# A change to a kernel

A Trainium2 kernel in raw Bass. Each change is traced through the code before it is run; then its result is given, and at the end why.

## The inputs

From the reference program:

~~~python
kernel_name = 'mk_vit_tower_cls_d2_tok_img512_r4_780754'
~~~

The reference program's inputs, by name, type and shape:

~~~text
x: float32 [16, 1, 128, 128]
cls_tok: float32 [1, 1, 128]
L0_tok_W1_w: float32 [128, 256]
L0_tok_W1_b: float32 [128]
L0_tok_W1_sw: float32 [128, 256]
L0_tok_W1_sb: float32 [128]
L0_tok_W2_w: float32 [128, 256]
L0_tok_W2_b: float32 [128]
L0_tok_W2_sw: float32 [128, 256]
L0_tok_W2_sb: float32 [128]
L0_tok_W3_w: float32 [128, 128]
L0_tok_W3_b: float32 [128]
L0_tok_eps_in1: float32 [256]
L0_tok_eps_out1: float32 [128]
L0_tok_eps_in2: float32 [256]
L0_tok_eps_out2: float32 [128]
L0_attn_w: float32 [511]
L0_attn_uv_w: float32 [128, 640]
L0_attn_o_w: float32 [256, 128]
L0_attn_gamma: float32 [2, 128]
L0_attn_beta: float32 [2, 128]
L0_attn_g: float32 []
L0_attn_res_scale: float32 [128]
L0_ffn_Wq: float32 [512, 128]
L0_ffn_bq: float32 [512]
L0_ffn_ln_g: float32 [64]
L0_ffn_ln_b: float32 [64]
L0_ffn_keys0: float32 [64, 32]
L0_ffn_keys1: float32 [64, 32]
L0_ffn_expert_down: float32 [4096, 128]
L0_ffn_expert_up: float32 [4096, 128]
L1_attn_Wq: float32 [128, 128]
L1_attn_Wk: float32 [128, 128]
L1_attn_Wv: float32 [128, 128]
L1_attn_Wo: float32 [128, 128]
L1_attn_W1: float32 [512, 128]
L1_attn_b1: float32 [512]
L1_attn_W2: float32 [128, 512]
L1_attn_b2: float32 [128]
L1_attn_g1: float32 [128]
L1_attn_be1: float32 [128]
L1_attn_g2: float32 [128]
L1_attn_be2: float32 [128]
L1_ffn_Wr: float32 [128, 8]
L1_ffn_br: float32 [8]
L1_ffn_W1: float32 [8, 128, 512]
L1_ffn_b1: float32 [8, 512]
L1_ffn_W2: float32 [8, 512, 128]
L1_ffn_b2: float32 [8, 128]
~~~

## The kernel

This version passes the check below. Parts that the changes do not touch are left out, as marked.

~~~python
from contextlib import ExitStack
import numpy as np
import concourse.bass as bass
from concourse import mybir
F32 = mybir.dt.float32
BF16 = mybir.dt.bfloat16
U32 = mybir.dt.uint32
F32R = mybir.dt.float32r
ALU = mybir.AluOpType
ACT = mybir.ActivationFunctionType
AX = mybir.AxisListType
P = 128
IMAGES = 16
PATCHES = 64
SEQ = PATCHES + 1
T = IMAGES * SEQ
Q = T // 4
HALF = 2 * Q
EIGHTH = Q // 2
NORMS = 320
CHUNK = IMAGES * PATCHES // 4
TILE = 104
NT = T // TILE
HEADS = 8
KEYS = 64
TOP = 16
LISTS = 2 * HEADS
DVE_A = 2
ACT_B = 7
ACT_EARLY = 5
DVE_B = 31
ROW_LEN = [TOP // (r + 1) for r in range(TOP)]
ROW_AT = [sum(ROW_LEN[:r]) for r in range(TOP)]
CAND = sum(ROW_LEN)
PAIR = 2 * CAND
PAIRS = HEADS // 2
QUAD = 4
GROUPS = TILE // QUAD
PER_BANK = 9
EA, EB = 4, 32
PARTS = 3
HD = 16
EXPERTS = 8
BIG = -1e30
ROUND = 12582912.0
COLS = {}
# ... lines 47 to 51 left out
NCOLS = sum(n for _, n in COLS.values())
LOADS = {
# ... lines 54 to 64 left out
def build(nc, I, y):
    with ExitStack() as ctx:
        start = {}
        def sb(name, shape, dt=F32):
            start[name] = -(-nc.sbuf_base // 32) * 32
            return ctx.enter_context(nc.sbuf_tensor(name, shape, dt))
        def rounded(name, place, at, *shape):
            return nc.alloc_sbuf_tensor_at(name, [P, *shape], F32R, offset=start[place] + 4 * at)
        def view(arena, at, *shape):
            n = int(np.prod(shape))
            names = " ".join("abcd"[:len(shape)])
            v = arena[:, at:at + n]
            if len(shape) == 1:
                return v
            return v.rearrange(f"p ({names}) -> p {names}", **dict(zip("abcd", shape)))
        sems = {}
        def sem(name):
            if name not in sems:
                sems[name] = ctx.enter_context(nc.semaphore(name))
            return sems[name]
        PS = ctx.enter_context(nc.psum_tensor("PS", [P, 8 * 512], F32))
        B = PS[:, :].rearrange("p (b n) -> p b n", b=8)
        L = {}
# ... lines 88 to 90 left out
        cols = L["cols"]
        def col(name, k=0):
            at = COLS[name][0] + k
            return cols[:, at:at + 1]
# ... lines 95 to 97 left out
        qln = view(arena1, 0, 4, T)
# ... lines 99 to 107 left out
        sq2 = view(arena2, 0, 4, T)
# ... lines 109 to 122 left out
        arena5 = sb("arena5", [P, IMAGES * HEADS * (HD + 1)])
# ... lines 124 to 144 left out
        inv = sb("inv", [P, Q])
# ... lines 146 to 207 left out
        def hold(eng, semaphore, value):
            eng.wait_ge(semaphore, value)
            eng.sem_inc(sem("held"), 1)
        def loaded(eng, name):
            eng.wait_ge(sem("in_" + group_of[name]), 16 * len(LOADS[group_of[name]]))
        def images(ap, n):
            return ap.rearrange("p (i s) -> p i s", i=n)
        def high_part(dve, out, x):
            return dve.tensor_copy(out, x)
        def halves(ap, hf):
            return ap[:, hf * HALF:(hf + 1) * HALF].rearrange("p (q n) -> p q n", q=2)
        def banks(first):
            return B[:, first:first + 2, 0:Q]
        def spread(pe, stat, x, at, n, bank):
            for q in range(4):
                last = pe.matmul(B[32 * q:32 * q + 32, bank, 0:n], L[stat][:, :], x[:, at + q * n:at + (q + 1) * n],
                                 start=True, stop=True)
            return last
        def gathered(pe, x, n, bank):
            for q in range(4):
                at = q * n % Q
                last = pe.matmul(B[:, bank + q * n // Q, at:at + n], L["back"][:, q, :], x, start=True, stop=True)
            return last
        def quarter(ap, c):
            return ap[:, c * Q:(c + 1) * Q]
        def ln_centre(pe, c, x):
            pe.matmul(B[:, 2 * c, 0:Q], L["centre"][:, :], quarter(x, c), start=True, stop=True) \
              .then_inc(sem("ln_centred"), 1)
        def ln_variance(pe, n, c):
            pe.wait_ge(sem("ln_squared"), 4 * n + c + 1)
            spread(pe, "mean", sq, c * Q, SEQ, 2 * c + 1).then_inc(sem("ln_variance"), 1)
        def ln_back(pe, n, c):
            pe.wait_ge(sem("ln_inverse"), 4 * n + c + 1)
            gathered(pe, inv[:, c * SEQ:(c + 1) * SEQ], SEQ, 2 * c + 1).then_inc(sem("ln_rstd"), 1)
        def ln_tensor(pe, n, x, ready, count):
            for c in range(4):
                pe.wait_ge(sem(ready), count(c))
                ln_centre(pe, c, x)
            for c in range(4):
                ln_variance(pe, n, c)
            for c in range(4):
                ln_back(pe, n, c)
        def ln_square(act, n, c):
            act.wait_ge(sem("ln_centred"), 4 * n + c + 1)
            act.activation(quarter(sq, c), B[:, 2 * c, 0:Q], ACT.Square).then_inc(sem("ln_squared"), 1)
        def ln_deviation(act, n, c):
            act.wait_ge(sem("ln_variance"), 4 * n + c + 1)
            act.activation(dev[:, c * SEQ:(c + 1) * SEQ], B[:, 2 * c + 1, 0:SEQ], ACT.Sqrt, bias=col("eps")) \
               .then_inc(sem("ln_std"), 1)
        def ln_scalar(act, n):
            warm(act, ACT.Sqrt, n)
            for c in range(4):
                ln_square(act, n, c)
            for c in range(4):
                ln_deviation(act, n, c)
        def ln_copy(dve, n, c, out):
            dve.wait_ge(sem("ln_squared"), 4 * n + c + 1)
            dve.tensor_copy(quarter(out, c), B[:, 2 * c, 0:Q]).then_inc(sem("ln_out"), 1)
        def ln_invert(dve, n, c):
            dve.wait_ge(sem("ln_std"), 4 * n + c + 1)
            dve.reciprocal(inv[:, c * SEQ:(c + 1) * SEQ], dev[:, c * SEQ:(c + 1) * SEQ]).then_inc(sem("ln_inverse"), 1)
        def ln_scale(dve, n, c, out):
            dve.wait_ge(sem("ln_rstd"), 4 * n + c + 1)
            dve.wait_ge(sem("ln_out"), 4 * n + c + 1)
            dve.tensor_tensor(quarter(out, c), quarter(out, c), B[:, 2 * c + 1, 0:Q], ALU.mult) \
               .then_inc(sem("ln_done"), 1)
        def ln_vector(dve, n, out):
            for c in range(4):
                ln_copy(dve, n, c, out)
            for c in range(4):
                ln_invert(dve, n, c)
            for c in range(4):
                ln_scale(dve, n, c, out)
        def warm(act, func, k):
            act.activation(warmed[:, k:k + 1], col("eps"), func)
        LN_GAU, LN_KEYS, LN_BLOCK, LN_POST1, LN_POST2, LN_MOE = range(6)
        @block.sync
        def _(sp):
            for name in group_of:
                if name == "mw1":
                    sp.wait_ge(sem("pk_scattered"), NT)
                sp.dma_start(L[name][tuple(slice(None) for _ in I[name].shape)], I[name]).then_inc(sem("in_" + group_of[name]), 16)
            sp.wait_ge(sem("out_ready"), 4)
            sp.dma_start(y, h[:, :]).then_inc(sem("out_stored"), 16)
            sp.wait_ge(sem("out_stored"), 16)
        @block.gpsimd
        def _(pool):
# ... lines 295 to 301 left out
            def onehot_weights(first=0):
                for a in range(first, EA):
                    last = pool.tensor_tensor(
                        aw[:, a].rearrange("p q c t -> p q (c t)"),
                        ah[:, a].rearrange("p c t -> p (c t)").unsqueeze(1).to_broadcast([PAIR, PARTS, PAIRS * TILE]),
                        xt[:, 0:PARTS * PAIRS, :].rearrange("p (q c) t -> p q (c t)", q=PARTS), ALU.mult)
                last.then_inc(sem("pk_aw"), 1)
            def scaled_values(i):
                hold(pool, sem("pk_index"), i + 1)
                pool.tensor_tensor(vi[:, 0], vi[:, 0], rn[:, bass.ds(i * LISTS, LISTS)].unsqueeze(2)
                                   .to_broadcast([TILE, LISTS, TOP]), ALU.mult).then_inc(sem("pk_values"), 1)
            def onehots(i):
                hold(pool, sem("pk_ab"), i * 3 + 3)
                for b in range(DVE_B, EB):
                    last = pool.tensor_scalar(bt[:, :, :, b, :], eb.rearrange("p (c j g) -> p c j g", c=PAIRS, j=QUAD),
                                              float(b), None, ALU.is_equal)
                last.then_inc(sem("pk_bt_pool"), 1)
            def weight_parts(i):
                parts = x4b[:, :, :].rearrange("p k (h c) -> p k h c", h=HEADS)
                hold(pool, sem("pk_sum"), i * 2 + 2)
                pool.tensor_tensor(wn[:, :, :], wu[:, :, :], wr[:, :].unsqueeze(2).to_broadcast([TILE, HEADS, CAND]),
                                   ALU.mult).then_inc(sem("pk_weights"), 1)
                hold(pool, sem("pk_part0"), i + 1)
                pool.tensor_tensor(rem[:, :, :], wn[:, :, :], parts[:, 0], ALU.subtract).then_inc(sem("pk_rem"), 1)
                hold(pool, sem("pk_part1"), i + 1)
                pool.tensor_tensor(parts[:, 2], rem[:, :, :], parts[:, 1], ALU.subtract).then_inc(sem("pk_part2"), 1)
            def pool_tile(i, prev):
                scaled_values(i)
                if prev:
                    pool.wait_ge(sem("pk_ah"), i)
                    onehot_weights()
                    onehots(i - 1)
                weight_parts(i)
# ... lines 335 to 339 left out
            onehot_weights(DVE_A)
            def rotated(hf):
                for k, out in ((0, qr), (1, kr1)):
                    pool.wait_ge(sem("rot_parts"), 4 * hf + 2 * k + 2)
                    pool.tensor_tensor(out[:, hf * HALF:(hf + 1) * HALF], rot[:, k, 0], rot[:, k, 1], ALU.add) \
                        .then_inc(sem("rot_done"), 1)
            def head_keys(i, u):
                pool.tensor_copy(qb[:, u, :], qr[:, bass.ds(i * SEQ, SEQ)]).then_inc(sem("at_operands"), 1)
                pool.tensor_tensor(
                    km[:, u, :, :], kr1[:, bass.ds(i * SEQ, SEQ)].unsqueeze(1).to_broadcast([P, HEADS, SEQ]),
                    L["headmask"][:, :].unsqueeze(2).to_broadcast([P, HEADS, SEQ]), ALU.mult) \
                    .then_inc(sem("at_operands"), 1)
# ... lines 352 to 380 left out
        def _(act):
# ... lines 382 to 390 left out
            for c in range(4):
                act.wait_ge(sem("tok_linear"), 2 * c + 2)
                act.activation(gexp[:, c, :], B[:, c, 0:CHUNK], ACT.Exp, bias=bn[:, 0:1]).then_inc(sem("tok_exp"), 1)
            ln_scalar(act, LN_GAU)
            for c in range(4):
                act.wait_ge(sem("ln_done"), 4 * LN_GAU + c + 1)
                act.activation(quarter(sq, c), quarter(xn, c), ACT.Square).then_inc(sem("l2_squared"), 1)
            for c in range(4):
                act.wait_ge(sem("l2_sum"), c + 1)
# ... lines 400 to 415 left out
            def gau_relu(c):
                act.wait_ge(sem("gau_biased"), c + 1)
                act.activation(relu[:, c % 2], biased[:, c % 2], ACT.Relu, scale=float(1.0 / np.sqrt(np.float32(P)))) \
                   .then_inc(sem("gau_relu"), 1)
            for c in range(0, 4, 2):
                gau_silu(c)
                gau_silu(c + 1)
                gau_relu(c)
                gau_relu(c + 1)
            ln_scalar(act, LN_KEYS)
            def queries(i):
                act.activation(qt[:, :, :], qln[:, :, bass.ds(i * TILE, TILE)], ACT.Copy).then_inc(sem("pk_qt"), 1)
            def squares(m):
                act.wait_ge(sem("q_centred"), m + 1)
                act.activation(halves(sq, m % 2), banks(2 * (m % 2)), ACT.Square, bias=bqc[:, m // 2:m // 2 + 1]) \
                   .then_inc(sem("q_squared"), 1)
            def deviation(m):
                act.wait_ge(sem("q_variance"), m + 1)
                act.activation(dev[:, m % 2 * EIGHTH:(m % 2 + 1) * EIGHTH], B[:, 4 + 2 * (m % 2), 0:EIGHTH], ACT.Sqrt, bias=col("eps")) \
                   .then_inc(sem("q_std"), 1)
            def affine(m):
                hf = m % 2
                act.wait_ge(sem("q_z"), m + 1)
                for out, func in ((qln, ACT.Identity), (sq2, ACT.Square)):
                    act.activation(out[:, m // 2, hf * HALF:(hf + 1) * HALF], z[:, hf, :], func,
                                   bias=col("lnb"), scale=col("lng")).then_inc(sem("q_ln"), 1)
            squares(0)
            deviation(0)
            for m in range(8):
                if m + 1 < 8:
                    squares(m + 1)
                if m:
                    affine(m - 1)
                if m + 1 < 8:
                    deviation(m + 1)
            act.wait_ge(sem("q_ln"), 14)
            queries(0)
            affine(7)
            def scores_out(i):
                act.wait_ge(sem("pk_scores"), i + 1)
                act.activation(s1[:, :, :].rearrange("p l e -> p (l e)"), PS[0:TILE, 0:LISTS * KEYS], ACT.Copy) \
                   .then_inc(sem("pk_s1"), 1)
            def indices_out(i):
                act.wait_ge(sem("pk_index"), i + 1)
                act.activation(vi[:, 1].rearrange("p l r -> p (l r)"), iu[:, :, :].rearrange("p l r -> p (l r)"),
                               ACT.Copy).then_inc(sem("pk_indices"), 1)
            def transposed_out(i):
                for k in range(2):
                    act.wait_ge(sem("pk_turned"), i * 2 + k + 1)
                    act.activation(xt[:, 8 * k:8 * k + 8, :].rearrange("p k t -> p (k t)"),
                                   PS[0:PAIR, (2 + k) * 512:(3 + k) * 512].bitcast(BF16)[:, 0:8 * TILE], ACT.Copy) \
                       .then_inc(sem("pk_xt"), 1)
            def softmax_terms(i):
                act.wait_ge(sem("pk_mneg"), i + 1)
                for k in range(HEADS):
                    last = act.activation(ex[:, k, :], cc[:, k, :], ACT.Exp, bias=mneg[:, k:k + 1])
                last.then_inc(sem("pk_exp"), 1)
                act.wait_ge(sem("pk_m"), i * 3 + 3)
                for k in range(HEADS):
                    last = act.activation(me[:, k, :], mm[:, k, :], ACT.Exp, bias=mneg[:, k:k + 1],
                                          accum_out=wz[:, k:k + 1])
                last.then_inc(sem("pk_total"), 1)
            def expert_out(i):
                act.wait_ge(sem("pk_cand"), i * 7 + 7)
                act.activation(x4b[:, PARTS, :], cc[:, HEADS:, :].rearrange("p h c -> p (h c)"), ACT.Copy) \
                   .then_inc(sem("pk_expert"), 1)
            def weight_parts(i):
                act.wait_ge(sem("pk_weights"), i + 1)
                act.activation(x4b[:, 0, :], wn[:, :, :].rearrange("p h c -> p (h c)"), ACT.Copy) \
                   .then_inc(sem("pk_part0"), 1)
                act.wait_ge(sem("pk_rem"), i + 1)
                act.activation(x4b[:, 1, :], rem[:, :, :].rearrange("p h c -> p (h c)"), ACT.Copy) \
                   .then_inc(sem("pk_part1"), 1)
            def b_onehots(i, first, end):
                act.wait_ge(sem("pk_ab"), i * 3 + 3)
                at = COLS["minus"][0]
                for b in range(first, end):
                    last = act.activation(far[:, b, :], eb[:, :], ACT.Abs, bias=cols[0:PAIR, at + b:at + b + 1])
                last.then_inc(sem("pk_far"), 1)
                act.wait_ge(sem("pk_far"), i * 2 + (1 if first == 0 else 2))
                for b in range(first, end):
                    last = act.activation(bt[:, :, :, b, :], far[:, b, :].rearrange("p (c j g) -> p c j g", c=PAIRS, j=QUAD),
                                          ACT.Relu, scale=-1.0, bias=1.0)
                last.then_inc(sem("pk_bt_act"), 1)
            def act_tile(i, prev, more):
                if not prev:
                    indices_out(i)
                if more:
                    act.wait_ge(sem("pk_scores"), i + 1)
                    queries(i + 1)
                if prev:
                    transposed_out(i - 1)
                if more:
                    act.wait_ge(sem("pk_lists"), i + 1)
                    scores_out(i + 1)
                if prev:
                    indices_out(i)
                    b_onehots(i - 1, 0, ACT_EARLY)
                softmax_terms(i)
                if prev:
                    b_onehots(i - 1, ACT_EARLY, ACT_B)
                expert_out(i)
                weight_parts(i)
            scores_out(0)
            act.wait_ge(sem("q_norm2"), 8)
            n = NT // 2 * LISTS
            for hf in range(2):
                act.activation(qn[:, hf * n:(hf + 1) * n], B[0:TILE, 7 - 2 * hf, NORMS:NORMS + n], ACT.Sqrt) \
                   .then_inc(sem("q_norm"), 1)
            for t in range(NT):
                act.wait_ge(sem("pk_inner"), t + 1)
                for j in range(QUAD):
                    r = slice(EB * j, EB * (j + 1))
                    src = B[r, 4 + t % 4, 0:EA * TILE].rearrange("p (a j g) -> p a j g", a=EA, j=QUAD)[:, :, j, :]
                    last = act.activation(gelu[r, :, t * GROUPS:(t + 1) * GROUPS], src, ACT.Gelu)
                last.then_inc(sem("pk_gelu"), 1)
            warm(act, ACT.Exp, 0)
            act_tile(0, False, True)
            with act.Fori(1, NT - 1) as i:
                act_tile(i, True, True)
            act_tile(NT - 1, True, False)
            transposed_out(NT - 1)
            b_onehots(NT - 1, 0, ACT_EARLY)
            warm(act, ACT.Sqrt, LN_BLOCK)
            for c in range(2):
                ln_square(act, LN_BLOCK, c)
            for c in range(2):
                ln_deviation(act, LN_BLOCK, c)
            for c in range(2, 4):
                ln_square(act, LN_BLOCK, c)
            for c in range(2, 4):
                ln_deviation(act, LN_BLOCK, c)
            for g in range(4):
                act.wait_ge(sem("at_v"), g + 1)
                act.activation(vaug[:, 4 * g:4 * g + 4, :, 0:HD],
# ... lines 551 to 554 left out
            def exps(i, u):
                act.wait_ge(sem("at_dif"), i + 1)
                act.activation(pe_[:, u, :, :], sd[:, u, :, :], ACT.Exp, scale=float(HD) ** -0.5) \
                   .then_inc(sem("at_exp"), 1)
            def probs_out(i, u):
                act.wait_ge(sem("at_turned"), i + 1)
                act.activation(pt[:, u, :, :].rearrange("p (b h) n -> p b (h n)", b=2),
                               B[0:SEQ, 4:6, 0:4 * SEQ], ACT.Copy).then_inc(sem("at_pt"), 1)
            def context_out(i):
                act.wait_ge(sem("at_cturned"), i + 1)
                act.activation(ct[:, bass.ds(i * SEQ, SEQ)], B[:, 7, 0:SEQ], ACT.Copy).then_inc(sem("at_ct"), 1)
# ... lines 566 to 577 left out
            for c in range(4):
                act.wait_ge(sem("ln_done"), 4 * LN_POST1 + c + 1)
                act.activation(quarter(x4, c), quarter(x2, c), ACT.Identity, bias=col("be1"), scale=col("g1")) \
                   .then_inc(sem("post1"), 1)
            for hf in range(2):
                for k in range(4):
                    act.wait_ge(sem("ff_up"), 4 * hf + k + 1)
                    act.activation(hid[:, k, :].rearrange("p (q n) -> p q n", q=2), banks(2 * (k % 2)), ACT.Relu,
                                   bias=col("b1", k)).then_inc(sem("ff_hid"), 1)
            ln_scalar(act, LN_POST2)
            for c in range(4):
                act.wait_ge(sem("ln_done"), 4 * LN_POST2 + c + 1)
                act.activation(quarter(x4, c), quarter(x2, c), ACT.Identity, bias=col("be2"), scale=col("g2")) \
                   .then_inc(sem("post2"), 1)
            ln_scalar(act, LN_MOE)
# ... lines 593 to 595 left out
            for k in range(2):
                act.wait_ge(sem("moe_turned"), k + 1)
                act.activation(mt[:, k * HALF:(k + 1) * HALF],
                               B[0:PARTS * EXPERTS, 6 + k, 0:Q].bitcast(BF16), ACT.Copy).then_inc(sem("moe_mt"), 1)
            act.sem_inc(sem("moe_mb"), 2)
            with act.Fori(0, 4) as c:
                for e in range(EXPERTS):
                    act.wait_ge(sem("moe_down"), c * 8 + e + 1)
                    for k in range(4):
                        act.wait_ge(sem("moe_up"), c * 32 + 4 * e + k + 1)
                        act.activation(mhid[:, e % 2, k, :], B[:, k, 0:Q], ACT.Relu, bias=col("mb1", 4 * e + k)) \
                           .then_inc(sem("moe_hid"), 1)
                    act.wait_ge(sem("moe_tmp"), c * 8 + e + 1)
# ... lines 609 to 611 left out
        def _(pe):
# ... lines 613 to 639 left out
            for c in range(4):
                pe.wait_ge(sem("l2_steps"), 2 * c + 2)
                gathered(pe, inv[:, c * SEQ:(c + 1) * SEQ], SEQ, 2 * c + 1).then_inc(sem("l2_inverse"), 1)
            def gau_in(c):
                k = 4 * (c % 2)
# ... lines 645 to 659 left out
            def gau_scores(c):
                k = 4 * (c % 2)
                pe.wait_ge(sem("gau_qk"), 2 * c + 2)
                for m in range(4):
                    last = pe.matmul(B[0:SEQ, k + 2, m * SEQ:(m + 1) * SEQ], kg[:, c % 2, m * SEQ:(m + 1) * SEQ],
                                     qg[:, c % 2, m * SEQ:(m + 1) * SEQ], start=True, stop=True)
                last.then_inc(sem("gau_scores"), 1)
            def gau_mix(c):
                u, k = c % 2, 4 * (c % 2)
                pe.wait_ge(sem("gau_kernel"), c + 1)
                pe.wait_ge(sem("gau_vtok"), 2 * c + 2)
                for blk in range(2):
                    for m in range(4):
                        last = pe.matmul(B[:, k + (1, 3)[blk], m * SEQ:(m + 1) * SEQ],
                                         vtok[:, u, m, blk * P:(blk + 1) * P], kern[:, u, m, :], start=True, stop=True)
                    last.then_inc(sem("gau_mixed"), 1)
            def gau_project(c):
                u, k = c % 2, 4 * (c % 2)
                pe.wait_ge(sem("gau_uo"), 2 * c + 2)
                for blk in range(2):
                    last = pe.matmul(B[:, k + 2, 0:Q], L["ow"][:, blk, :], uo[:, u, blk, :],
                                     start=(blk == 0), stop=(blk == 1))
                last.then_inc(sem("gau_out"), 1)
# ... lines 683 to 695 left out
            loaded(pe, "mean64")
            def q_centre(m):
                if m >= 2:
                    pe.wait_ge(sem("q_shifted"), m - 1)
                for q in range(2):
                    at = (2 * (m % 2) + q) * Q
                    last = pe.matmul(B[:, 2 * (m % 2) + q, 0:Q], wqc[:, m // 2, :], x2[:, at:at + Q],
                                     start=True, stop=True)
                last.then_inc(sem("q_centred"), 1)
            def q_variance(m):
                pe.wait_ge(sem("q_squared"), m + 1)
                if m >= 2:
                    pe.wait_ge(sem("q_z"), m - 1)
                spread(pe, "mean64", sq, m % 2 * HALF, EIGHTH, 4 + 2 * (m % 2)).then_inc(sem("q_variance"), 1)
            loaded(pe, "blk32")
            def q_norms(m):
                pe.wait_ge(sem("q_ln"), 2 * m + 2)
                k, hf = m // 2, m % 2
                for t in range(NT // 2):
                    at = NORMS + t * LISTS + 4 * k
                    token = hf * HALF + t * TILE
                    last = pe.matmul(B[0:TILE, 7 - 2 * hf, at:at + 4], sq2[:, k, token:token + TILE],
                                     L["blk32"][:, :], start=True, stop=True)
                last.then_inc(sem("q_norm2"), 1)
            pe.wait_ge(sem("ln_done"), 4 * LN_KEYS + 2)
            q_centre(0)
            pe.wait_ge(sem("ln_done"), 4 * LN_KEYS + 4)
            q_centre(1)
            q_variance(0)
            for m in range(8):
                if m + 1 < 8:
                    q_variance(m + 1)
                if 2 <= m < 7:
                    q_norms(m - 2)
                if m + 2 < 8:
                    q_centre(m + 2)
                pe.wait_ge(sem("q_inverse"), m + 1)
                gathered(pe, inv[:, m % 2 * EIGHTH:(m % 2 + 1) * EIGHTH], EIGHTH, 4 + 2 * (m % 2)).then_inc(sem("q_rstd"), 1)
            def pk_scores(i):
                pe.wait_ge(sem("pk_qt"), i + 1)
                for k in range(PAIRS):
                    last = pe.matmul(PS[0:TILE, k * 256:(k + 1) * 256], qt[:, k, :], kbd[:, :], start=True, stop=True)
                last.then_inc(sem("pk_scores"), 1)
            def pk_turn(i):
                pe.wait_ge(sem("pk_part2"), i + 1)
                pe.wait_ge(sem("pk_expert"), i + 1)
                for k in range((PARTS + 1) * PAIRS):
                    bank = PS[0:PAIR, (2 + k // 8) * 512:(3 + k // 8) * 512].bitcast(BF16)
                    arr, pr = k // PAIRS, k % PAIRS
                    last = pe.transpose(bank[:, (k % 8) * TILE:(k % 8 + 1) * TILE],
                                        x4b[:, arr, pr * PAIR:(pr + 1) * PAIR], L["identb"][0:TILE, 0:TILE])
                    if k % 8 == 7:
                        last.then_inc(sem("pk_turned"), 1)
            def pk_scatter(i, last_tile=False):
                pe.wait_ge(sem("pk_bt"), i + 1)
                pe.wait_ge(sem("pk_bt_pool"), i + 1)
# ... lines 752 to 761 left out
            def pk_up(i):
                pe.wait_ge(sem("pk_wg"), i * 4 + 4)
                pe.wait_ge(sem("pk_h"), i + 1)
                for a in range(EA):
                    for q in range(PARTS):
                        last = pe.matmul(B[:, 4, 0:TILE], L["up"][:, a, :], wg[:, :, 0:GROUPS, a, q],
                                         start=(a == 0 and q == 0), stop=(a == EA - 1 and q == PARTS - 1))
                last.then_inc(sem("pk_out"), 1)
            def pe_tile(i, prev, more):
                if prev:
                    pk_turn(i - 1)
                if more:
                    pe.wait_ge(sem("pk_s1"), i + 1)
                    pk_scores(i + 1)
                if prev == 2:
                    pk_up(i - 2)
                if prev:
                    pk_scatter(i - 1)
            pe.wait_ge(sem("kbd_ready"), 5)
            loaded(pe, "identb")
            loaded(pe, "up")
            pk_scores(0)
            for m in (5, 6, 7):
                pe.wait_ge(sem("q_z"), min(m + 2, 8))
                q_norms(m)
            loaded(pe, "down")
            pe.wait_ge(sem("q_norm"), 2)
            for t in range(NT):
                if t >= 4:
                    pe.wait_ge(sem("pk_gelu"), t - 3)
                for a in range(EA):
                    last = pe.matmul(B[:, 4 + t % 4, a * TILE:(a + 1) * TILE], L["down"][:, a, :],
                                     x2[:, t * TILE:(t + 1) * TILE], start=True, stop=True)
                last.then_inc(sem("pk_inner"), 1)
            pe_tile(0, 0, True)
            pe.wait_ge(sem("pk_gelu"), NT)
            pe_tile(1, 1, True)
            with pe.Fori(2, NT - 1) as i:
                pe_tile(i, 2, True)
            pe_tile(NT - 1, 2, False)
            pk_turn(NT - 1)
            pe.wait_ge(sem("pk_h"), NT // 2 + 1)
            ln_centre(pe, 0, h)
# ... lines 805 to 821 left out
            pe.wait_ge(sem("ln_done"), 4 * LN_BLOCK + 2)
            for hf in range(2):
                for k in range(4):
                    if hf:
                        pe.wait_ge(sem("rot_parts"), k + 1)
                    elif k == 2:
                        pe.wait_ge(sem("ln_done"), 4 * LN_BLOCK + 4)
                    for q in range(2):
                        at = (2 * hf + q) * Q
                        last = pe.matmul(B[:, 2 * k + q, 0:Q], L["qkv"][:, k, :], x2[:, at:at + Q],
                                         start=True, stop=True)
# ... lines 833 to 840 left out
            def at_scores(i, u):
                pe.wait_ge(sem("at_operands"), i * 2 + 2)
                for b in range(2):
                    last = pe.matmul(B[0:SEQ, 2 * u + b, 0:4 * SEQ], qb[:, u, :],
                                     km[:, u, 4 * b:4 * b + 4, :].rearrange("p h n -> p (h n)"), start=True, stop=True)
                last.then_inc(sem("at_scores"), 1)
            def at_turn(i, u):
                pe.wait_ge(sem("at_exp"), i + 1)
                for hh in range(HEADS):
                    last = pe.transpose(B[0:SEQ, 4 + hh // 4, (hh % 4) * SEQ:(hh % 4 + 1) * SEQ], pe_[:, u, hh, :],
                                        L["ident"][0:SEQ, 0:SEQ])
                last.then_inc(sem("at_turned"), 1)
            def at_context(i, u):
                pe.wait_ge(sem("at_pt"), i + 1)
                for hh in range(HEADS):
                    last = pe.matmul(B[0:SEQ, 6, hh * (HD + 1):(hh + 1) * (HD + 1)], pt[:, u, hh, :],
                                     vaug[:, bass.ds(i, 1), hh, :].rearrange("p i d -> p (i d)"),
                                     start=True, stop=True)
                last.then_inc(sem("at_context"), 1)
            def at_cturn(i, u):
                pe.wait_ge(sem("at_cn"), i + 1)
                pe.wait_ge(sem("at_ct"), i + 1)
                pe.transpose(B[:, 7, 0:SEQ], cn[:, u, :, :].rearrange("p h d -> p (h d)"), L["ident"][0:SEQ, 0:SEQ]) \
                  .then_inc(sem("at_cturned"), 1)
            def at_step(i, u):
                pe.wait_ge(sem("at_dif"), i)
                at_scores(i + 1, 1 - u)
                at_cturn(i - 2, u)
                at_context(i - 1, 1 - u)
                at_turn(i, u)
# ... lines 871 to 896 left out
            loaded(pe, "w2")
            for hf in range(2):
                pe.wait_ge(sem("post1"), 2 * hf + 2)
                for k in range(4):
                    if 4 * hf + k >= 2:
                        pe.wait_ge(sem("ff_hid"), 4 * hf + k - 1)
                    for q in range(2):
                        at = (2 * hf + q) * Q
                        last = pe.matmul(B[:, 2 * (k % 2) + q, 0:Q], L["w1"][:, k, :], x4[:, at:at + Q],
                                         start=True, stop=True)
                    last.then_inc(sem("ff_up"), 1)
                pe.wait_ge(sem("ff_hid"), 4 * hf + 4)
                pe.wait_ge(sem("ln_done"), 4 * LN_POST1 + 4)
                for q in range(2):
# ... lines 911 to 922 left out
            def split_products(out, pairs, first=True, last=True):
                for n, (w, x) in enumerate(pairs):
                    made = pe.matmul(out, w, x, start=first and n == 0,
                                     stop=last and n == len(pairs) - 1)
                return made
            def moe_up(c, e, at):
                for k in range(4):
                    pe.wait_ge(sem("moe_hid"), c * 32 + 4 * e + k + 1)
                    wh, wl = w1h[:, e, k * P:(k + 1) * P], w1l[:, e, k * P:(k + 1) * P]
                    split_products(B[:, k, 0:Q], ((wh, xh[:, at]), (wl, xh[:, at]), (wh, xl[:, at]))) \
                        .then_inc(sem("moe_up"), 1)
# ... lines 934 to 947 left out
            def moe_down(c, e):
                n, u, out = c * 8 + e, e % 2, B[:, 4 + e % 2, 0:Q]
                pe.wait_ge(sem("moe_split"), n * 3 + 2)
                pe.wait_ge(sem("moe_tmp"), n + 1)
                split_products(out, [(w[:, e, k, :], mhh[:, u, k, :]) for k in range(4) for w in (w2h, w2l)],
                               last=False)
                pe.wait_ge(sem("moe_split"), n * 3 + 3)
                split_products(out, [(w2h[:, e, k, :], mhl[:, u, k, :]) for k in range(2)], first=False, last=False)
                pe.wait_ge(sem("moe_hl_pool"), n + 1)
                split_products(out, [(w2h[:, e, k, :], mhl[:, u, k, :]) for k in range(2, 4)], first=False) \
                    .then_inc(sem("moe_down"), 1)
            def moe_quarter(c, last_quarter):
                for e in range(EXPERTS):
                    hold(pe, sem("moe_mb"), c * 8 + e + 1)
                    pe.matmul(B[:, 6 + e % 2, 0:Q], L["selm"][:, e, :], mt[:, bass.ds(c * Q, Q)],
                              start=True, stop=True).then_inc(sem("moe_mask"), 1)
                    if e + 1 < EXPERTS:
                        moe_up(c, e + 1, bass.ds(c * Q, Q))
                    elif not last_quarter:
                        moe_up(c + 1, 0, bass.ds(c * Q + Q, Q))
                    moe_down(c, e)
# ... lines 969 to 972 left out
        def _(dve):
# ... lines 974 to 977 left out
            for br in range(2):
                dve.scalar_tensor_tensor(bn[:, br:br + 1], col(("w1sb", "w2sb")[br]), noise[:, 4 + br:5 + br],
                                         col(("w1b", "w2b")[br]), ALU.mult, ALU.add).then_inc(sem("tok_weight_steps"), 1)
            loaded(dve, "tokw")
            for br in range(2):
# ... lines 983 to 998 left out
            hv = h[:, :].rearrange("p (i s) -> p i s", i=IMAGES)
            dve.tensor_copy(hv[:, :, 0:1], col("cls").unsqueeze(1).to_broadcast([P, IMAGES, 1])) \
               .then_inc(sem("tok_h"), 1)
            dve.wait_ge(sem("key_norm"), 1)
# ... lines 1003 to 1010 left out
            def tok_ratio(c):
                dve.wait_ge(sem("tok_exp"), c + 1)
                dve.tensor_scalar(gcap[:, c, :], gexp[:, c, :], float(np.exp(20.0)), None, ALU.min) \
                   .then_inc(sem("tok_num"), 1)
                dve.wait_ge(sem("tok_num"), 3 * c + 1)
                dve.scalar_tensor_tensor(gnum[:, c, :], gcap[:, c, :], 2.0, gcap[:, c, :], ALU.add, ALU.mult) \
                   .then_inc(sem("tok_num"), 1)
                dve.wait_ge(sem("tok_num"), 3 * c + 2)
                dve.tensor_scalar(gden[:, c, :], gnum[:, c, :], 2.0, None, ALU.add).then_inc(sem("tok_num"), 1)
                dve.wait_ge(sem("tok_num"), 3 * c + 3)
                dve.reciprocal(grec[:, c, :], gden[:, c, :]).then_inc(sem("tok_rec"), 1)
            def tok_product(c):
                dve.wait_ge(sem("tok_tanh"), c + 1)
                dve.scalar_tensor_tensor(gmul[:, c, :], B[:, c, 0:CHUNK], bn[:, 0:1], gact[:, c, :],
                                         ALU.add, ALU.mult).then_inc(sem("tok_mish"), 1)
                dve.wait_ge(sem("tok_mish"), c + 1)
                dve.scalar_tensor_tensor(prod[:, c, :], B[:, c, CHUNK:2 * CHUNK], bn[:, 1:2], gmul[:, c, :],
                                         ALU.add, ALU.mult).then_inc(sem("tok_prod"), 1)
            def tok_tokens(c):
                dve.wait_ge(sem("tok_third"), c + 1)
                dve.scalar_tensor_tensor(
                    hv[:, 4 * c:4 * c + 4, 1:SEQ], B[:, 4 + c % 2, 0:CHUNK].rearrange("p (i s) -> p i s", i=4),
                    col("w3b"), L["pos"][:, :].unsqueeze(1).to_broadcast([P, 4, PATCHES]), ALU.add, ALU.add) \
                    .then_inc(sem("tok_h"), 1)
            tok_ratio(0)
# ... lines 1036 to 1053 left out
            for c in range(4):
# ... lines 1055 to 1057 left out
                dve.wait_ge(sem("l2_steps"), 2 * c + 1)
                dve.reciprocal(inv[:, at], dev[:, at]).then_inc(sem("l2_steps"), 1)
            for c in range(4):
                dve.wait_ge(sem("l2_inverse"), c + 1)
                dve.scalar_tensor_tensor(quarter(x2, c), quarter(xn, c), col("g"), B[:, 2 * c + 1, 0:Q],
                                         ALU.mult, ALU.mult).then_inc(sem("l2_done"), 1)
            loaded(dve, "relpos")
            def gau_qk(c):
                u = c % 2
                dve.wait_ge(sem("gau_base"), c + 1)
                for k, out in enumerate((qg, kg)):
                    dve.tensor_scalar(out[:, u, :], base[:, u, :], col("gamma", k), col("beta", k), ALU.mult, ALU.add) \
                       .then_inc(sem("gau_qk"), 1)
            def gau_bias(c):
                dve.wait_ge(sem("gau_scores"), c + 1)
                dve.tensor_tensor(biased[:, c % 2], B[0:SEQ, 4 * (c % 2) + 2, 0:Q].rearrange("p (i s) -> p i s", i=4),
                                  L["relpos"][:, :].unsqueeze(1).to_broadcast([SEQ, 4, SEQ]), ALU.add) \
                   .then_inc(sem("gau_biased"), 1)
            def gau_gate(c):
                u, k = c % 2, 4 * (c % 2)
                for blk in range(2):
                    dve.wait_ge(sem("gau_mixed"), 2 * c + blk + 1)
                    dve.tensor_tensor(uo[:, u, blk, :], B[:, k + (1, 3)[blk], 0:Q], ug[:, u, blk, :], ALU.mult) \
                       .then_inc(sem("gau_uo"), 1)
            def gau_add(c):
                u, at = c % 2, c * Q
                dve.wait_ge(sem("gau_out"), c + 1)
                dve.scalar_tensor_tensor(gres[:, u, :], xn[:, at:at + Q], col("res"), B[:, 4 * u + 2, 0:Q],
                                         ALU.mult, ALU.add).then_inc(sem("gau_h"), 1)
                dve.wait_ge(sem("gau_h"), 2 * c + 1)
                dve.tensor_tensor(h[:, at:at + Q], h[:, at:at + Q], gres[:, u, :], ALU.add).then_inc(sem("gau_h"), 1)
# ... lines 1089 to 1094 left out
                gau_gate(c + 1)
                gau_add(c)
                gau_add(c + 1)
            ln_vector(dve, LN_KEYS, x2)
            def q_shift(m):
                dve.wait_ge(sem("q_squared"), m + 1)
                if m >= 2:
                    dve.wait_ge(sem("q_ln"), 2 * (m - 2) + 2)
                dve.tensor_scalar(halves(z.rearrange("p f n -> p (f n)"), m % 2), banks(2 * (m % 2)),
                                  bqc[:, m // 2:m // 2 + 1], None, ALU.add).then_inc(sem("q_shifted"), 1)
            def q_invert(m):
                dve.wait_ge(sem("q_std"), m + 1)
                at = slice(m % 2 * EIGHTH, (m % 2 + 1) * EIGHTH)
                dve.reciprocal(inv[:, at], dev[:, at]).then_inc(sem("q_inverse"), 1)
            q_shift(0)
            q_invert(0)
            for m in range(8):
                if m + 1 < 8:
                    q_shift(m + 1)
                dve.wait_ge(sem("q_rstd"), m + 1)
                zz = halves(z.rearrange("p f n -> p (f n)"), m % 2)
                dve.tensor_tensor(zz, zz, banks(4 + 2 * (m % 2)), ALU.mult).then_inc(sem("q_z"), 1)
                if m + 1 < 8:
                    q_invert(m + 1)
            vals = vi[:, 0]
            def top8(i):
                hold(dve, sem("pk_s1"), i + 1)
                for l in range(LISTS):
                    last = dve.max(vals[:, l, 0:8], s1[:, l, :])
                last.then_inc(sem("pk_top8"), 1)
            def top8_index(i):
                hold(dve, sem("pk_top8"), i * 2 + 1)
                for l in range(LISTS):
                    dve.max_index(iu[:, l, 0:8], vals[:, l, 0:8], s1[:, l, :])
                    last = dve.match_replace(s2[:, l, :], vals[:, l, 0:8], s1[:, l, :], BIG)
                last.then_inc(sem("pk_lists"), 1)
            def next8(i):
                hold(dve, sem("pk_lists"), i + 1)
                for l in range(LISTS):
                    last = dve.max(vals[:, l, 8:16], s2[:, l, :])
                last.then_inc(sem("pk_top8"), 1)
            def next8_index(i):
                hold(dve, sem("pk_top8"), i * 2 + 2)
                for l in range(LISTS):
                    last = dve.max_index(iu[:, l, 8:16], vals[:, l, 8:16], s2[:, l, :])
                last.then_inc(sem("pk_index"), 1)
# ... lines 1141 to 1158 left out
            def b_onehots(first, end):
                for b in range(first, end):
                    last = dve.tensor_scalar(bt[:, :, :, b, :], eb.rearrange("p (c j g) -> p c j g", c=PAIRS, j=QUAD),
                                             float(b), None, ALU.is_equal)
                return last
            def candidates(i, prev):
                v = vi[:, :, :, :].rearrange("p k (h l) r -> p (k h) l r", l=2)
                first, second = v[:, :, 0, :], v[:, :, 1, :]
# ... lines 1167 to 1177 left out
                dve.tensor_tensor(cc[:, :, ROW_AT[8]:CAND], first[:, :, 8:16],
                                  second[:, :, 0:1].to_broadcast([TILE, LISTS, 8]), ALU.add) \
                   .then_inc(sem("pk_cand"), 1)
                if prev:
                    b_onehots(DVE_B - 9, DVE_B - 8)
                hold(dve, sem("pk_cand"), i * 7 + 7)
                for k in range(HEADS):
                    last = dve.max(mm[:, k, 0:8], cc[:, k, :])
                last.then_inc(sem("pk_m"), 1)
                if prev:
                    b_onehots(DVE_B - 8, DVE_B - 7)
                hold(dve, sem("pk_m"), i * 3 + 1)
# ... lines 1190 to 1192 left out
                last.then_inc(sem("pk_m"), 1)
                if prev:
                    b_onehots(DVE_B - 7, DVE_B - 6)
                hold(dve, sem("pk_m"), i * 3 + 2)
                for k in range(HEADS):
                    last = dve.max(mm[:, k, 8:16], c2[:, k, :])
                last.then_inc(sem("pk_m"), 1)
                if prev:
                    b_onehots(DVE_B - 6, DVE_B - 5)
                hold(dve, sem("pk_m"), i * 3 + 3)
                for k in range(HEADS):
                    last = dve.match_replace(c2[:, k, :], mm[:, k, 8:16], c2[:, k, :], BIG)
                last.then_inc(sem("pk_taken"), 1)
                if prev:
                    b_onehots(DVE_B - 5, DVE_B).then_inc(sem("pk_bt"), 1)
            def weights(i):
                dve.wait_ge(sem("pk_exp"), i + 1)
                dve.wait_ge(sem("pk_taken"), i + 1)
                dve.scalar_tensor_tensor(wu[:, :, :], c2[:, :, :], 0.1 * BIG, ex[:, :, :], ALU.is_lt, ALU.mult) \
                   .then_inc(sem("pk_sum"), 1)
                dve.wait_ge(sem("pk_total"), i + 1)
                dve.reciprocal(wr[:, :], wz[:, :]).then_inc(sem("pk_sum"), 1)
            def activate_weights(i, j):
                dve.wait_ge(sem("pk_scattered"), i + 1)
                r = slice(EB * j, EB * (j + 1))
                own = B[r, 5:8, 0:PER_BANK * 48].rearrange("p k (g t n) -> p k g t n", g=PER_BANK, t=QUAD)[:, :, :, j, :]
                dve.tensor_tensor(
                    wg[r, j, :, :, :].rearrange("p (k g) a q -> p k g a q", k=3),
                    own.rearrange("p k g (a q) -> p k g a q", a=EA),
                    gelu[r, :, bass.ds(i * GROUPS, 3 * PER_BANK)].rearrange("p a (k g) -> p k g a", k=3).unsqueeze(4)
                    .to_broadcast([EB, 3, PER_BANK, EA, PARTS]), ALU.mult).then_inc(sem("pk_wg"), 1)
            def add_experts(i):
                dve.wait_ge(sem("pk_out"), i + 1)
                at = bass.ds(i * TILE, TILE)
                dve.tensor_tensor(h[:, at], h[:, at], B[:, 4, 0:TILE], ALU.add).then_inc(sem("pk_h"), 1)
            def dve_tile(i, prev):
                top8(i)
                if prev == 0:
                    dve.wait_ge(sem("q_norm"), 2)
                    dve.tensor_scalar(qnc[:, :], qn[:, :], 1e-12, None, ALU.max).then_inc(sem("q_inorm"), 1)
                    dve.wait_ge(sem("q_inorm"), 1)
                    dve.reciprocal(rn[:, :], qnc[:, :]).then_inc(sem("q_inorm"), 1)
                top8_index(i)
                if prev == 2:
                    activate_weights(i - 2, 0)
                next8(i)
                if prev == 2:
                    activate_weights(i - 2, 1)
                next8_index(i)
                if prev:
                    expert_digits(i - 1, prev == 2)
                    b_onehots(ACT_B, DVE_B - 9)
# ... lines 1245 to 1285 left out
            for hf in range(2):
                for k in range(4):
                    dve.wait_ge(sem("rot_linear"), 4 * hf + k + 1)
                    if hf and k % 2 == 0:
                        dve.wait_ge(sem("rot_done"), k // 2 + 1)
# ... lines 1291 to 1294 left out
            def at_shift(i, u):
                dve.wait_ge(sem("at_scores"), i + 1)
                sc = B[0:SEQ, 2 * u:2 * u + 2, 0:4 * SEQ].rearrange("p b (h n) -> p b h n", h=4)
                dve.tensor_reduce(mx[:, u, :].rearrange("p (b h) -> p b h", b=2), sc, AX.X, ALU.max) \
                   .then_inc(sem("at_max"), 1)
                dve.wait_ge(sem("at_max"), i + 1)
                dve.tensor_tensor(sd[:, u, :, :].rearrange("p (b h) n -> p b h n", b=2), sc,
                                  mx[:, u, :].rearrange("p (b h) -> p b h", b=2).unsqueeze(3)
                                  .to_broadcast([SEQ, 2, 4, SEQ]), ALU.subtract).then_inc(sem("at_dif"), 1)
            def at_normalise(i, u):
                cx = B[0:SEQ, 6, 0:HEADS * (HD + 1)].rearrange("p (h d) -> p h d", h=HEADS)
                dve.wait_ge(sem("at_context"), i + 1)
                dve.reciprocal(rs[:, u, :], cx[:, :, HD]).then_inc(sem("at_rs"), 1)
                dve.wait_ge(sem("at_rs"), i + 1)
                dve.tensor_tensor(cn[:, u, :, :], cx[:, :, 0:HD],
                                  rs[:, u, :].unsqueeze(2).to_broadcast([SEQ, HEADS, HD]),
                                  ALU.mult).then_inc(sem("at_cn"), 1)
# ... lines 1312 to 1331 left out
            for hf in range(2):
                dve.wait_ge(sem("ff_down"), hf + 1)
                dve.scalar_tensor_tensor(halves(xn, hf), banks(4 + 2 * hf), col("b2"), halves(x4, hf),
                                         ALU.add, ALU.add).then_inc(sem("ff_res"), 1)
# ... lines 1336 to 1382 left out
            def split_hidden(c, e):
                n, u = c * 8 + e, e % 2
                for k in range(2):
                    dve.wait_ge(sem("moe_hid"), n * 4 + 2 * k + 6)
                    high_part(dve, mhh[:, u, 2 * k:2 * k + 2, :], mhid[:, u, 2 * k:2 * k + 2, :]) \
                        .then_inc(sem("moe_split"), 1)
                dve.wait_ge(sem("moe_split"), n * 3 + 1)
                dve.tensor_tensor(mhl[:, u, 0:2, :], mhid[:, u, 0:2, :], mhh[:, u, 0:2, :], ALU.subtract).then_inc(sem("moe_split"), 1)
# ... lines 1391 to 1405 left out
            def experts_of_quarter(c, last_quarter):
                for e in range(EXPERTS):
                    if e + 1 < EXPERTS:
                        split_hidden(c, e + 1)
                    elif not last_quarter:
                        split_hidden(c + 1, 0)
                    accumulate(c, e)
                dve.wait_ge(sem("moe_acc"), c * 8 + 8)
                at = bass.ds(c * Q, Q)
                dve.tensor_tensor(h[:, at], h[:, at], macc[:, :], ALU.add).then_inc(sem("out_ready"), 1)
                dve.wait_ge(sem("out_ready"), c + 1)
# ... lines 1417 to 1419 left out
def layouts(x, cls_tok, **w):
# ... lines 1421 to 1463 left out
    out["down"] = np.tile(a["L0_ffn_expert_down"][:P].T.reshape(P, EA, 1, EB), (1, 1, QUAD, 1)).reshape(P, EA, P)
    out["identb"] = np.eye(P, dtype=mybir.dt.np(BF16))
    out["up"] = np.tile(a["L0_ffn_expert_up"][:P].reshape(EA, EB, P).transpose(1, 0, 2), (QUAD, 1, 1))
# ... lines 1467 to 1469 left out
    inv = (1.0 / (f(10000.0) ** (np.arange(0, HD, 2, dtype=f) / f(HD)))).astype(f)
# ... lines 1471 to 1481 left out
    part = np.tile(np.eye(EXPERTS, dtype=mybir.dt.np(BF16)), (PARTS, 1))
# ... lines 1483 to 1486 left out
def kernel(**inputs):
# ... lines 1488 to 1491 left out
    for name, v in layouts(**inputs).items():
        v = np.ascontiguousarray(v)
        arrays["in_" + name + "_dram"] = v
        aps[name] = nc.dram_tensor("in_" + name + "_dram", v.shape, mybir.dt.from_np(v.dtype), kind="ExternalInput").ap()
    y = nc.dram_tensor("out_dram", (P, T), F32, kind="ExternalOutput").ap()
# ... lines 1497 to 1500 left out
~~~

## The check

Each version is built for the chip and then run in the instruction-level simulator with its race detector on. The run must end, and the outputs must be finite and agree with the reference within bounds. A version can fail by a data race, a semaphore race, a deadlock, NaN or inf, wrong values, a read of memory that it has not written, or a refusal by the build. The simulator fills memory that was never written with NaN and refuses most reads of bytes that still belong to an earlier tile.

## Change 1, to the kernel above

~~~diff
--- before.py
+++ after.py
@@ -433,24 +433,26 @@
                 act.wait_ge(sem("q_variance"), m + 1)
                 act.activation(dev[:, m % 2 * EIGHTH:(m % 2 + 1) * EIGHTH], B[:, 4 + 2 * (m % 2), 0:EIGHTH], ACT.Sqrt, bias=col("eps")) \
                    .then_inc(sem("q_std"), 1)
-            def affine(m):
+            def affine(m, out, func):
                 hf = m % 2
                 act.wait_ge(sem("q_z"), m + 1)
-                for out, func in ((qln, ACT.Identity), (sq2, ACT.Square)):
-                    act.activation(out[:, m // 2, hf * HALF:(hf + 1) * HALF], z[:, hf, :], func,
-                                   bias=col("lnb"), scale=col("lng")).then_inc(sem("q_ln"), 1)
+                act.activation(out[:, m // 2, hf * HALF:(hf + 1) * HALF], z[:, hf, :], func,
+                               bias=col("lnb"), scale=col("lng")).then_inc(sem("q_ln"), 1)
             squares(0)
             deviation(0)
             for m in range(8):
                 if m + 1 < 8:
                     squares(m + 1)
                 if m:
-                    affine(m - 1)
+                    affine(m - 1, qln, ACT.Identity)
                 if m + 1 < 8:
                     deviation(m + 1)
+                if m:
+                    affine(m - 1, sq2, ACT.Square)
             act.wait_ge(sem("q_ln"), 14)
             queries(0)
-            affine(7)
+            affine(7, qln, ACT.Identity)
+            affine(7, sq2, ACT.Square)
             def scores_out(i):
                 act.wait_ge(sem("pk_scores"), i + 1)
                 act.activation(s1[:, :, :].rearrange("p l e -> p (l e)"), PS[0:TILE, 0:LISTS * KEYS], ACT.Copy) \
@@ -498,9 +500,7 @@
                                           ACT.Relu, scale=-1.0, bias=1.0)
                 last.then_inc(sem("pk_bt_act"), 1)
             def act_tile(i, prev, more):
-                if not prev:
-                    indices_out(i)
-                if more:
+                if more and prev:
                     act.wait_ge(sem("pk_scores"), i + 1)
                     queries(i + 1)
                 if prev:
@@ -517,6 +517,7 @@
                 expert_out(i)
                 weight_parts(i)
             scores_out(0)
+            queries(1)
             act.wait_ge(sem("q_norm2"), 8)
             n = NT // 2 * LISTS
             for hf in range(2):
@@ -529,6 +530,7 @@
                     src = B[r, 4 + t % 4, 0:EA * TILE].rearrange("p (a j g) -> p a j g", a=EA, j=QUAD)[:, :, j, :]
                     last = act.activation(gelu[r, :, t * GROUPS:(t + 1) * GROUPS], src, ACT.Gelu)
                 last.then_inc(sem("pk_gelu"), 1)
+            indices_out(0)
             warm(act, ACT.Exp, 0)
             act_tile(0, False, True)
             with act.Fori(1, NT - 1) as i:
@@ -723,14 +725,14 @@
             q_centre(1)
             q_variance(0)
             for m in range(8):
+                pe.wait_ge(sem("q_inverse"), m + 1)
+                gathered(pe, inv[:, m % 2 * EIGHTH:(m % 2 + 1) * EIGHTH], EIGHTH, 4 + 2 * (m % 2)).then_inc(sem("q_rstd"), 1)
                 if m + 1 < 8:
                     q_variance(m + 1)
+                if m + 2 < 8:
+                    q_centre(m + 2)
                 if 2 <= m < 7:
                     q_norms(m - 2)
-                if m + 2 < 8:
-                    q_centre(m + 2)
-                pe.wait_ge(sem("q_inverse"), m + 1)
-                gathered(pe, inv[:, m % 2 * EIGHTH:(m % 2 + 1) * EIGHTH], EIGHTH, 4 + 2 * (m % 2)).then_inc(sem("q_rstd"), 1)
             def pk_scores(i):
                 pe.wait_ge(sem("pk_qt"), i + 1)
                 for k in range(PAIRS):
@@ -780,9 +782,10 @@
             pe.wait_ge(sem("kbd_ready"), 5)
             loaded(pe, "identb")
             loaded(pe, "up")
-            pk_scores(0)
             for m in (5, 6, 7):
                 pe.wait_ge(sem("q_z"), min(m + 2, 8))
+                if m == 7:
+                    pk_scores(0)
                 q_norms(m)
             loaded(pe, "down")
             pe.wait_ge(sem("q_norm"), 2)
@@ -1110,12 +1113,13 @@
             q_invert(0)
             for m in range(8):
                 if m + 1 < 8:
-                    q_shift(m + 1)
+                    q_invert(m + 1)
+                dve.wait_ge(sem("q_shifted"), m + 1)
                 dve.wait_ge(sem("q_rstd"), m + 1)
                 zz = halves(z.rearrange("p f n -> p (f n)"), m % 2)
                 dve.tensor_tensor(zz, zz, banks(4 + 2 * (m % 2)), ALU.mult).then_inc(sem("q_z"), 1)
                 if m + 1 < 8:
-                    q_invert(m + 1)
+                    q_shift(m + 1)
             vals = vi[:, 0]
             def top8(i):
                 hold(dve, sem("pk_s1"), i + 1)
~~~

### Trace

1. Hunks in order.
   - ACT `affine` is split: `qln` first, then `deviation(m+1)`, then `sq2`. It touches `z`, `qln`, `sq2`, `q_ln`.
   - `act_tile` drops its tile-0 `indices_out` and tile-0 `queries(1)`. It touches `qt`, `vi`, `pk_qt`, `pk_indices`.
   - `queries(1)` goes after `scores_out(0)`; `indices_out(0)` goes after the Gelu loop.
   - In the PE loop `gathered(m)` comes first and `q_centre(m+2)` precedes `q_norms(m-2)`. It touches banks 0-7, `inv`, `q_rstd`.
   - `pk_scores(0)` moves between `q_norms(6)` and `q_norms(7)`. It touches banks 0, 1.
   - In the DVE loop `q_invert(m+1)` leads, a `q_shifted` wait is added, and `q_shift(m+1)` goes last.

2. Can the three reordered queues wait in a circle? Trip m=0.
   - PE has issued centre 0, centre 1 and variance 0. ACT runs `squares(0)`, `deviation(0)`; DVE runs shift 0, invert 0.
   - PE `gathered(0)` needs `q_inverse` 1, which is met. `q_variance(1)` needs `q_squared` 2, and `squares(1)` needs `q_centred` 2, also met. `q_centre(2)` needs `q_shifted` 1, met.
   - ACT `deviation(1)` needs `q_variance` 2. DVE `q_invert(1)` needs `q_std` 2, then `z(0)` needs `q_rstd` 1. `q_shift(1)` needs `q_squared` 2.
   
   All of these run.

3. Middle trip, m=4.
   - PE `gathered(4)` needs `q_inverse` 5, from DVE trip 3. `q_variance(5)` needs `q_squared` 6 and `q_z` 4, from `z(3)` in trip 3. `squares(5)` needs `q_centred` 6, and centre 5 was issued in PE trip 3.
   - `q_centre(6)` needs `q_shifted` 5, from shift 4 at the end of DVE trip 3. `q_norms(2)` needs `q_ln` 6, from ACT trip 3.
   - ACT: `squares(5)`, `affine(3, qln)` on `q_z` 4, `deviation(5)` on `q_variance` 6, `affine(3, sq2)`, giving `q_ln` 8.
   - DVE: `q_invert(5)` on `q_std` 6, `z(4)` on `q_rstd` 5, then `q_shift(5)` on `q_squared` 6 and `q_ln` 8. That last wait needs `sq2(3)`, which sits behind `deviation(5)`, whose variance 5 needs only `z(3)`.
   
   No cycle forms.

4. Last trip, m=7. PE issues only `gathered(7)`, on `q_inverse` 8 from DVE trip 6. DVE runs `z(7)`, giving `q_z` 8. ACT runs both affines of 6, bringing `q_ln` to 14, so the wait for 14 is met and `queries(0)` runs, then affine 7 brings 16. `q_norms` 0 to 4 ran in trips 2 to 6 and 5 to 7 run afterwards, so `q_norm2` reaches 8.

5. Is `z` overwritten while affine still reads it? `q_shift(m+1)` rewrites the half that `affine(m-1)` reads. For m+1=5 it waits `q_ln` 2*3+2=8, which counts both halves of the split affine 0..3, since ACT increments in queue order: qln(0), sq2(0), qln(1), and so on. The count still means the same, so the split is harmless. `z(m)` multiplies in place right after shift m was issued on DVE. The VectorE page says a same-engine read after write is not safe by itself; the added `dve.wait_ge(sem("q_shifted"), m + 1)` closes it.

6. `sq`, `dev` and `inv` each have two halves.
   - `squares(m+1)` overwrites what variance m-1 read. It waits `q_centred` m+2, and centre m+1 follows variance m-1 on PE. The Trainium skill's TensorE page states that matmuls start and complete in program order, so the increment covers the older read.
   - `deviation(m+1)` overwrites the `dev` half read by invert m-1. It waits for variance m+1, now behind `gathered(m)`, which waited `q_inverse` m+1.
   - `q_invert(m+1)` overwrites the `inv` half read by `gathered(m-1)`. It waits `q_std` m+2, behind variance m+1, behind `gathered(m)`.
   
   The new order strengthens the last two.

7. Banks 4 to 7. T=1040, Q=260, EIGHTH=130. `gathered(m)` writes banks 4,5 for even m and 6,7 for odd m, columns 0:260. Variance writes 4 or 6. `q_norms` writes bank 7 (hf 0) or 5 (hf 1), columns 320 up to 400. The PSUM page says a PE write and another engine's read in one bank and quadrant collide even in disjoint columns.
   - `q_norms(2)` in trip 4 writes bank 7; `z(3)` reads 6,7. PE has already waited `q_z` 4 in `q_variance(5)`, so `z(3)` is over, and `z(5)` needs a later `gathered(5)`. Concurrent `z(4)` reads 4,5, and `deviation(5)` reads 6 only.
   - Odd trip 5: `q_norms(3)` writes bank 5; `z(4)` is covered by the `q_z` 5 wait in variance 6, and `z(5)` reads 6,7.
   - `gathered(m)` over `z(m-2)`'s banks: variance m waited `q_z` m-1. Over `deviation(m)`: `q_inverse` m+1 implies it finished.
   - `start=True` on gathered clears only bits, so finished norm columns keep their data.

8. Banks 0 to 3. `q_centre(m+2)` writes the pair read by squares m and shift m. `q_shifted` m+1 covers both, since shift m waited `q_squared` m+1. ACT squares m+1 and DVE shift m+1 read the same pair, with the shift behind `q_squared` m+2.

9. `pk_scores(0)` writes banks 0,1 after PE waited `q_z` 8. DVE `q_shift(6)` precedes `z(6)` and squares 6 precedes it too. Its own wait is `pk_qt` 1, from `queries(0)`, which comes before affine 7 on ACT, so it does not depend on `q_norms(7)`. `q_norms(5)` under `q_z` 7 writes bank 5 after `z(6)`; 6 and 7 are under `q_z` 8.

10. Does `queries(1)` overwrite `qt` while `pk_scores(0)` reads it? `scores_out(0)` just before it waits `pk_scores` 1, whose increment is on the last matmul. Its input `qln[:, :, 104:208]` lies in half 0, written by affines 0, 2, 4, 6, covered by the earlier `q_ln` 14 wait on ACT. PE `pk_scores(1)` needs `pk_qt` 2 and `pk_s1` 1; both come. Later, i=1 waits `pk_scores` 2 and issues `queries(2)`; i=NT-2=8 issues `queries(9)`. Total `pk_qt` is 10, no tile twice. The dropped tile-0 wait is repeated inside `scores_out(1)` as `pk_scores` 2.

11. `indices_out(0)` now waits `pk_index` 1 before `warm`. DVE reaches it with `pk_s1` 1, `q_norm` 2 and its own lists, all incremented earlier on ACT. Tiles 1 and up call it under `if prev`, so the count stays one per tile. `dve_tile` and `candidates` are partly left out; the printed part of tile 0 needs nothing later from ACT.

12. No fault was found. The riskiest new access is `q_norms(m-2)` into bank 5 or 7 next to DVE's reads by z; it is closed by `pe.wait_ge(sem("q_z"), m - 1)` inside the preceding `q_variance`. Second is the in-place z directly after shift, closed by the added `q_shifted` wait. The forecast is a pass; left-out overlays of the arenas remain the only doubt.

Verdict before the run: it passes the check (chance of passing: 90 in 100).

### Result

The version passed the check.

## Why change 1 passed

A near version failed with a data race:

~~~text
RaceCondition: Single-core race (core 0)
READ(arena5) without proper synchronization with prior op WRITE(arena5) which is DVE instruction #124, but this READ is only synchronized with DVE instructions through #123.
Prior Instruction I-3779 : DVE TensorScalarPtr wait:S[q_squared]>=2 out=[dt.float32@arena5_set+520:[[2176, 128], [1, 520]]] in=[dt.float32@PS_set+1024:[[4096, 128], [512, 2], [1, 260]], dt.float32@bqc_set:[[4, 128], [1, 1]]] op0=AluOpType.add reverse0=False op1=AluOpType.bypass reverse1=False apply_transpose=False is_tensor_scalar_addr=False is_scalar_tensor_tensor=False is_tensor_tensor_scan=False negate_second_output=False  update:S[q_shifted]++1
[cut]
~~~

From that version to this one:

~~~diff
--- before.py
+++ after.py
@@ -501,7 +501,5 @@
                 last.then_inc(sem("pk_bt_act"), 1)
             def act_tile(i, prev, more):
-                if not prev:
-                    indices_out(i)
-                if more:
+                if more and prev:
                     act.wait_ge(sem("pk_scores"), i + 1)
                     queries(i + 1)
@@ -520,4 +518,5 @@
                 weight_parts(i)
             scores_out(0)
+            queries(1)
             act.wait_ge(sem("q_norm2"), 8)
             n = NT // 2 * LISTS
@@ -532,4 +531,5 @@
                     last = act.activation(gelu[r, :, t * GROUPS:(t + 1) * GROUPS], src, ACT.Gelu)
                 last.then_inc(sem("pk_gelu"), 1)
+            indices_out(0)
             warm(act, ACT.Exp, 0)
             act_tile(0, False, True)
@@ -783,7 +783,8 @@
             loaded(pe, "identb")
             loaded(pe, "up")
-            pk_scores(0)
             for m in (5, 6, 7):
                 pe.wait_ge(sem("q_z"), min(m + 2, 8))
+                if m == 7:
+                    pk_scores(0)
                 q_norms(m)
             loaded(pe, "down")
@@ -1114,4 +1115,5 @@
                 if m + 1 < 8:
                     q_invert(m + 1)
+                dve.wait_ge(sem("q_shifted"), m + 1)
                 dve.wait_ge(sem("q_rstd"), m + 1)
                 zz = halves(z.rearrange("p f n -> p (f n)"), m % 2)
~~~

The easiest place to break is the in-place multiply `dve.tensor_tensor(zz, zz, ...)`, which reads what `q_shift(m)` wrote into the same half of `z`. At least two orderings covered it before the change. `q_shift(m)` preceded `q_invert(m)`, so `gathered(m)`'s `q_inverse` wait covered the shift. For m up to 5, `q_centre(m+2)`, with its `q_shifted` m+1 wait, also came before `gathered(m)`. The new order puts `q_invert(m+1)` before `q_shift(m+1)` and `gathered(m)` before `q_centre(m+2)`, so `q_rstd` no longer implies the shift for m ≥ 1. `dve.wait_ge(sem("q_shifted"), m + 1)` restores it.

The near version lacks that line. The message names the write: `q_squared`>=2, `arena5_set+520`, 520 elements, `q_shifted`, which is `q_shift(1)`, #124. The reader is cut off; likely it is the multiply of trip 1. The count fits: `q_invert(2)` waits `q_std` 3, from `deviation(2)`, which follows the `q_z` 1 wait in `affine(0, qln, ...)`. That covers the multiply of trip 0, #123, and not #124.

The deciding rule, that queue order alone does not order this pair, is the message's. The VectorE page agrees that same-engine read-after-write is unsafe, but measured one intervening op as removing it; `q_invert(2)` intervenes here, so the checker is stricter. At m=7 no op intervenes (not run on a chip).

The trace in hindsight. The forecast was right. Step 5 decided it, naming the added `q_shifted` wait; step 12 ranked this risk only second.

False in step 3: "whose variance 5 needs only z(3)". `q_variance(5)` also waits `q_squared` 6 and stands behind `gathered(4)`, which waits `q_inverse` 5; both are still met.

False in step 5, "right after shift m", and step 12, "directly after shift": for m below 7, `q_invert(m+1)` lies between.

False in step 10: "The dropped tile-0 wait is repeated inside `scores_out(1)` as `pk_scores` 2". The dropped wait was `pk_scores` 1, still made by `scores_out(0)`.

The pass settles step 12's arena doubt for the simulator only. Step 11 rested partly on left-out lines of `dve_tile` and `candidates`. Its "all incremented earlier on ACT" is false for DVE's own lists: `pk_top8` and `pk_lists` are incremented on DVE; only `pk_s1` and `q_norm` come from ACT.

To carry over. When a reorder moves a producer behind the instruction whose semaphore used to cover it, check the in-place consumer on the same Vector queue for a wait that still covers the producer (here one on the producer's own semaphore) or an explicit drain, since issue order there does not order the read after the write.
